# A change to a kernel

A Trainium2 kernel in raw Bass. Each change is traced through the code before it is run; then its result is given, and at the end why.

## The inputs

From the reference program:

~~~python
kernel_name = 'mk_gps_d1_gnn_r8_9af66a'
~~~

The reference program's inputs, by name, type and shape:

~~~text
x: float32 [12500, 256]
src: int32 [200000]
dst: int32 [200000]
edge_weight: float32 [200000]
L0_gnn_W_l: float32 [256, 256]
L0_gnn_b_l: float32 [256]
L0_gnn_W_r: float32 [256, 256]
L0_mix_Wq: float32 [256, 256]
L0_mix_Wk: float32 [256, 256]
L0_mix_Wv: float32 [256, 256]
L0_mix_Wm: float32 [256, 256]
L0_mix_W1: float32 [512, 512]
L0_mix_W2: float32 [512, 256]
L0_mix_g1: float32 [256]
L0_mix_b1: float32 [256]
L0_mix_g2: float32 [256]
L0_mix_b2: float32 [256]
L0_ffn_attention_mask: float32 [8, 1, 1, 512]
L0_ffn_wr: float32 [256, 1]
L0_ffn_br: float32 [1]
L0_ffn_w1: float32 [256, 1024]
L0_ffn_b1: float32 [1024]
L0_ffn_w2: float32 [1024, 256]
L0_ffn_b2: float32 [256]
~~~

## The kernel

This version passes the check below. Parts that the changes do not touch are left out, as marked.

~~~python
import numpy as np
import concourse.bass as bass
from concourse import mybir
from contextlib import ExitStack
f32 = mybir.dt.float32
f16 = mybir.dt.float16
f32r = mybir.dt.float32r
i32 = mybir.dt.int32
ALU = mybir.AluOpType
ACT = mybir.ActivationFunctionType
AX = mybir.AxisListType
P = 128
N, D, E = 12500, 256, 200000
NBLK = -(-N // P)
NPAD = NBLK * P
LASTROWS = N - (NBLK - 1) * P
NSUP = NBLK // 2
SB = 2 * P
TPG = 4
GE = TPG * P
KG, MG = 2, 6
NG = NSUP * (KG + MG)
RING = 6
# ... lines 24 to 26 left out
CH = -(-NG // P)
LASTC = FULLG - (CH - 1) * P
PADNODE = NPAD - 1
HEADS = 8
DH = D // HEADS
HPC = P // DH
LN_EPS, ATT_EPS = 1e-5, 1e-6
HF = 4 * D
KK = max(1, N // 2) - 1
# ... lines 36 to 47 stand in the diff
LNS, LNT = 4, 3
OHN = 4
GPAD = (NG * GE - E) // P
NBATCH = NBLK // BPB
LASTCUT = ((0, 4), (4, BPB))
GROW = 2 * D + 4
GRING, GBANKS, LRING = 4, 4, 3
GCH = 7
NFIRST = 30
GCOEF = 4
AGW = D + 1
assert NBLK % 2 == 0 and NSEL % 2 == 1 and NBLK % BPB == 0 and NBLK % PCH == 0 and NG * GE >= E and NG <= CH * P
assert NSUP % GCH == 0 and 0 < LASTC < P and KG * 3 == RING and MG == RING and MFULL % 2 == 0
def past(i, k):
    return not isinstance(i, int) or i >= k
# ... lines 63 to 77 left out
def alone(eng, stood):
    eng.sem_inc(stood, 1)
# ... lines 80 to 84 left out
    def link(self, ins):
        self.n += 1
        ins.then_inc(self.sem, 1)
        self.eng.wait_ge(self.sem, self.base + self.n)
def build(nc, x, src, dst, W_l, b_l, W_r, Wq, Wk, Wv, Wm, W1, W2, g1, b1, g2, b2, wr, br, w1, fb1, w2, fb2, out):
    ds = bass.ds
    ctx = ExitStack()
    with ctx:
        def sb(name, shape, dt=f32):
            return ctx.enter_context(nc.sbuf_tensor(name, shape, dt))
        def sem(name):
            return ctx.enter_context(nc.semaphore(name))
        xtab = nc.dram_tensor("xtab", (NPAD, 2 * D), f16, kind="Internal").ap()
        bounds_d = nc.dram_tensor("bounds_d", (CH * P, 2), i32, kind="Internal").ap()
# ... lines 99 to 107 left out
        def flat(v):
            return v.rearrange("p a b -> p (a b)")
# ... lines 110 to 117 left out
        gath_raw = sb("gath_raw", [P, RING * TPG * GROW // 2])
# ... lines 119 to 134 left out
        wtok = sb("wtok", [P, NBLK])
# ... lines 136 to 148 left out
        iotaf = sb("iotaf", [P, P])
        blkbase = sb("blkbase", [P, NBLK + 1])
        pcol = sb("pcol", [P, 1])
# ... lines 152 to 164 left out
        work = sb("work", [P, 7184])
# ... lines 166 to 168 left out
        def part(base, a, shape):
            n = int(np.prod(shape))
            v = base[:, a:a + n]
            if len(shape) == 2:
                v = v.rearrange("p (a b) -> p a b", a=shape[0])
            if len(shape) == 3:
                v = v.rearrange("p (a b c) -> p a b c", a=shape[0], b=shape[1])
            return v
        ps = ctx.enter_context(nc.psum_tensor("ps", [P, 8, 512], f32))
        BA, BB, BC, BD, BE, BF, BG = range(7)
# ... lines 179 to 181 left out
        def bank(b, shape=(2, 256)):
            return part(ps[:, b, :], 0, shape)
        cst = sem("cst")
        stood = sem("stood")
        wts_in = sem("wts_in")
        wlr_in = sem("wlr_in")
        ffw_in = sem("ffw_in")
# ... lines 189 to 216 left out
        grp_used = sem("grp_used")
# ... lines 218 to 280 left out
        base_out = sem("base_out")
        coef_set = sem("coef_set")
        coef_out = sem("coef_out")
        s_cnt = sem("s_cnt")
        s_tot = sem("s_tot")
        s_tab_set = sem("s_tab_set")
        s_in_col = sem("s_in_col")
        s_lane = sem("s_lane")
        s_a = sem("s_a")
        s_mm = sem("s_mm")
        s_idx = sem("s_idx")
        fstage = [sem(f"fstage{i}") for i in range(FSLOTS)]
        f_in = [sem(f"f_in{i}") for i in range(FSLOTS)]
        f_T_ps = sem("f_T_ps")
        f_wh = sem("f_wh")
        f_wl = sem("f_wl")
# ... lines 297 to 309 left out
        ln_t = [gath_raw[:, s * BPB * D:(s + 1) * BPB * D].bitcast(f16).rearrange("p (b c) -> p b c", c=2 * D)
# ... lines 311 to 315 left out
        kx = [part(work, 512 * s, (2, D)) for s in range(3)]
        kxn = part(work, 1536, (2, D))
        kxT = [part(work, 2048 + 512 * s, (2, SB)) for s in range(3)]
        kmin = part(work, 3584, (2, D))
        kk_s = part(work, 4096, (2, D))
        vaug = part(work, 4608, (2, 2, P + 1))
        qmin = part(work, 5136, (2, SB))
        qout = [part(work, 5648 + 512 * s, (2, SB)) for s in range(3)]
        mx = [part(work, 512 * s, (2, D)) for s in range(2)]
        mxT = [part(work, 1024 + 512 * s, (2, SB)) for s in range(2)]
        mq = [part(work, 2048 + 512 * s, (2, SB)) for s in range(2)]
        mmsgT = part(work, 3072, (2, SB))
        mynT = part(work, 3584, (2, SB))
        mmsg = myn = part(work, 4096, (2, D))
        mh1 = part(work, 4608, (4, SB))
        mr = [part(work, 5632 + 512 * s, (2, D)) for s in range(2)]
        gr = [part(work, 512 * s, (2, D)) for s in range(4)]
        glin = [part(lin_raw, 2 * D + 4 * D * s, (2, 2 * D)) for s in range(LRING)]
        gma = [part(work, 2048 + 512 * s, (2, D)) for s in range(2)]
        gaT = [part(work, 3072 + 512 * s, (2, SB)) for s in range(2)]
        gx = [agg[:, 2 * i:2 * i + 2, 0:D] for i in range(NSUP)]
        ident_r = lin_raw[:, 0:P]
        gkeep = gath_raw[:, 512 * GRING:512 * GRING + 2560]
        gmv = part(gkeep, 0, (NBLK, 2))
        gf, gb, gg, gdot, gve, grc = (gkeep[:, 256 + 128 * k:256 + 128 * k + NBLK] for k in range(6))
        gcoef = part(gkeep, 1024, (NBLK, GCOEF))
        gsum = gkeep[:, 1500:1501]
        gjunk = part(gkeep, 1536, (2, D))
        lin_h = [part(flat(wkv_s[:, :, :]), 512 * s, (2, D)).bitcast(f32r) for s in range(2)]
        lin_l = [wq_s[:, :, :], part(work, 6656, (2, D))]
        raw_i = work[0:1, 3584:3584 + 2 * NG].bitcast(i32)
        raw_f = work[0:1, 5648:5648 + 2 * NG].rearrange("o (g k) -> o g k", k=2)
        raw_c, raw_n = (work[0:1, a:a + NG - 1] for a in (6480, 5136))
# ... lines 349 to 371 stand in the diff
        frow = [part(pool2, 2048 + 1024 * k, (2, 2 * D)) for k in range(FSLOTS)]
        f_xh = [part(pool2r, 5120 + 512 * k, (2, SB)) for k in range(FSLOTS)]
        f_xl = [part(pool2r, 14848 + 512 * k, (2, SB)) for k in range(FSLOTS)]
        fo = [part(pool2, 6656 + 512 * k, (2, D)) for k in range(FSLOTS)]
        fh = part(pool2, 8192, (HF // P, SB))
        f_junk = part(pool2, 10240, (2, D))
        fw1_s = part(pool2, 10752, (2, HF))
        fw2_s = part(pool2, 10752 + 2 * HF, (HF // P, D))
        fh_h = part(pool2r, 16384, (HF // P, SB))
        fw1_h = part(pool2r, 20480, (2, HF))
        fw2_h = part(pool2r, 20480 + 2 * HF, (HF // P, D))
        fh_l = part(pool2r, 8192, (HF // P, SB))
        fw1_l = part(pool2r, 10752, (2, HF))
        fw2_l = part(pool2r, 10752 + 2 * HF, (HF // P, D))
        def seg_values(eng, etype, g0, n):
            table = bnd[0:1, :, :].rearrange("o g k -> o (g k)")
            ap = table[0:1, 3 * g0:3 * g0 + 3 * n] if isinstance(g0, int) else table[0:1, ds(g0 * 3, 3 * n)]
# ... lines 389 to 394 left out
        def m_first(i):
            return KG * NSUP + MG * i - (max(0, i - MFULL) if isinstance(i, int) else 0)
        def m_groups(i):
            return MG - 1 if isinstance(i, int) and i >= MFULL else MG
        def place(g):
            return g % RING, g // RING
        def m_place(i, t):
            if isinstance(i, int):
# ... lines 403 to 405 left out
        tail = list(range(NG - TAIL, NG))
# ... lines 407 to 409 left out
        later_loads = [(wm_s[:, :, :], Wm.rearrange("(k p) n -> p k n", p=P)),
                       (w1_s[:, :, :], W1.rearrange("(k p) n -> p k n", p=P)),
                       (w2_s[:, :, :], W2.rearrange("(k p) n -> p k n", p=P)),
                       (bl_s[:, :], b_l.unsqueeze(0).to_broadcast([P, D])),
                       (g2_s[:, :], g2.unsqueeze(0).to_broadcast([P, D])),
                       (b2_s[:, :], b2.unsqueeze(0).to_broadcast([P, D])),
                       (fb2_s[:, :], fb2.unsqueeze(0).to_broadcast([P, D])),
                       (wr_s[:, :], wr.rearrange("d o -> o d").to_broadcast([P, D])),
                       (br_s[:, :], br.unsqueeze(0).to_broadcast([P, 1])),
# ... lines 419 to 421 left out
        def bcast(v, n, w=D):
            return v.unsqueeze(1).to_broadcast([P, n, w])
        block = ctx.enter_context(nc.Block())
        @block.sync
        def _(e):
# ... lines 427 to 465 left out
            e.dma_start(raw_i, bounds_d[0:NG, :].rearrange("(o g) k -> o (g k)", o=1)).then_inc(bnd_in, 16)
# ... lines 467 to 469 left out
            def k_io(i, s, j):
# ... lines 471 to 475 left out
                e.dma_start(turned(xt_d, i), flat(kxT[s])).then_inc(xt_out[s], 16)
                e.wait_ge(k_Q, i + 1)
                e.dma_start(turned(q_d, i), flat(qout[s])).then_inc(q_out[s], 16)
# ... lines 479 to 483 left out
            def m_load(i, s):
                e.dma_start(mx[s], rows(x, 2 * i)).then_inc(m_x_in[s], 16)
                e.dma_start(flat(mq[s]), turned(q_d, i)).then_inc(m_q_in[s], 16)
            def m_load_xT(i, s):
                e.dma_start(flat(mxT[s]), turned(xt_d, i)).then_inc(m_xT_in[s], 16)
            m_load(0, 0)
            m_load_xT(0, 0)
            def l_store(i, s):
                e.wait_ge(l_lo, i + 1)
                to = turned(lin_d, i)
                e.dma_start(to[:, 0:2 * D], flat(lin_h[s].bitcast(f32))).then_inc(l_out[s], 16)
                e.dma_start(to[:, 2 * D:4 * D], flat(lin_l[s])).then_inc(l_out[s], 16)
            def m_io(i, s, j):
# ... lines 497 to 501 left out
                if past(i, 2):
                    e.wait_ge(m_r, i - 1)
                    e.dma_start(turned(r_d, i - 2), flat(mr[s])).then_inc(r_out[s], 16)
# ... lines 505 to 512 left out
            e.dma_start(turned(r_d, NSUP - 2), flat(mr[(NSUP - 2) % 2])).then_inc(r_out[(NSUP - 2) % 2], 16)
            def g_load(i):
                s = i % GRING
                e.dma_start(flat(gr[s]), turned(r_d, i)).then_inc(g_in[s], 16)
# ... lines 517 to 525 left out
            e.dma_start(turned(r_d, NSUP - 1), flat(mr[(NSUP - 1) % 2])).then_inc(r_out[(NSUP - 1) % 2], 16)
            def g_store(p):
                e.wait_ge(g_base, p + 1)
                e.dma_start(rows(out, 2 * p), gx[p]).then_inc(base_first if p < NFIRST else base_out, 16)
# ... lines 530 to 538 left out
            e.wait_ge(base_first, 16 * NFIRST)
            e.wait_ge(g_ma, NSUP)
            e.wait_ge(g_T_ps, NSUP)
            e.dma_start(fw1_s, w1.rearrange("(k p) n -> p k n", p=P)).then_inc(ffw_in, 16)
            e.dma_start(fw2_s, w2.rearrange("(k p) n -> p k n", p=P)).then_inc(ffw_in, 16)
            e.wait_ge(coef_set, 1)
            e.dma_start(coef_d.rearrange("(p b) k -> p (b k)", p=P), flat(gcoef)).then_inc(coef_out, 16)
# ... lines 546 to 548 left out
        def _(e):
# ... lines 550 to 559 left out
            e.affine_select(out=hm, in_=ones[:, :].rearrange("p (h d) -> p h d", d=DH), compare_op=ALU.is_ge, fill=0.0,
                            base=0, pattern=[[-DH, P // DH], [0, DH]], channel_multiplier=1).then_inc(cst, 1)
            e.wait_ge(cst, 5)
            e.affine_select(out=hm, in_=hm, compare_op=ALU.is_ge, fill=0.0,
                            base=DH - 1, pattern=[[DH, P // DH], [0, DH]], channel_multiplier=-1).then_inc(cst, 1)
            e.affine_select(out=lastvalid[:, :], in_=ones[:, 0:1], compare_op=ALU.is_gt, fill=0.0,
                            base=LASTROWS, pattern=[[0, 1]], channel_multiplier=-1).then_inc(cst, 1)
            e.iota(iotaf[:, :], pattern=[[1, P]], base=0, channel_multiplier=0,
# ... lines 568 to 570 left out
            e.iota(pcol[:, :], pattern=[[0, 1]], base=0, channel_multiplier=1,
# ... lines 572 to 582 left out
            for g in range(NG):
                s = g % RING
                if g >= RING:
                    e.wait_ge(grp_used, g - RING + 1)
                    alone(e, stood)
                for t in range(TPG):
                    if g * TPG + t >= NG * TPG - GPAD:
                        continue
                    e.indirect_dma_start(
                        out=gath[:, TPG * s + t, 0:2 * D], out_offset=None, in_=xtab[:, :],
                        in_offset=bass.IndirectOffsetOnAxis(ap=srcI[:, g, t:t + 1], axis=0)
# ... lines 594 to 598 left out
            for i in range(NSUP):
                if i >= LRING:
                    e.wait_ge(g_ps, i - LRING + 1)
                    alone(e, stood)
                e.dma_start(flat(glin[i % LRING]), turned(lin_d, i)).then_inc(lin_in[i % LRING], 16)
            e.wait_ge(s_idx, 1)
            e.wait_ge(base_first, 16 * NFIRST)
            e.wait_ge(base_out, 16 * (NSUP - NFIRST))
            e.wait_ge(coef_out, 16)
            def f_gather(i, s, n):
                c = sel_idx[:, ds(2 * i, n), :] if not isinstance(i, int) else sel_idx[:, 2 * i:2 * i + n, :]
                e.tensor_copy(fstg[s][:, 0:n, :], c).then_inc(fstage[s], 1)
            def f_io(i, s, j):
                end = isinstance(i, int) and i == FSTEPS - 1
                n, r = (1, LASTSEL) if end else (2, P)
# ... lines 614 to 629 stand in the diff
                e.wait_ge(f_o, i + 1)
                alone(e, stood)
                for u in range(n):
                    e.indirect_dma_start(out=out[:, :], in_=fo[s][0:r, u, :], in_offset=None,
                                         out_offset=bass.IndirectOffsetOnAxis(ap=fstg[s][0:r, u, 0:1], axis=0)
                                         ).then_inc(f_out[s], 16)
# ... lines 636 to 639 left out
        def _(e):
# ... lines 641 to 650 left out
            def ln_stats(m):
# ... lines 652 to 656 left out
                alone(e, stood)
# ... lines 658 to 662 left out
                v.reciprocal(ln_rc, ln_ve).then_inc(ln_var, 1)
            def ln_shift(m):
                e.wait_ge(ln_rstd, m + 1)
                c = slice(m * BPB, (m + 1) * BPB)
                v.scalar_tensor_tensor(out=nmr[:, c], in0=mv[:, :, 0], scalar=-1.0, in1=rstd[:, c],
                                       op0=ALU.mult, op1=ALU.mult).then_inc(ln_tab, 1)
            def ln_low(m):
                e.wait_ge(ln_hi, m + 1)
                t = ln_t[m % LNT]
                v.tensor_tensor(t[:, :, D:2 * D], ln_x[m], t[:, :, 0:D], ALU.subtract).then_inc(ln_lo, 1)
            def ln_low_last(m):
                t = ln_t[m % LNT]
                for h, (a, z) in enumerate(LASTCUT):
                    e.wait_ge(ln_hi, m + 1 + h)
                    v.tensor_tensor(t[:, a:z, D:2 * D], ln_x[m][:, a:z, :], t[:, a:z, 0:D], ALU.subtract).then_inc(ln_lo, 1)
            def dst_chunk(c):
                n = min(P, NG - c * P)
# ... lines 680 to 691 left out
            v.tensor_reduce(lo_hi[:, :, 0], edges_f[:, 1, :, :], AX.X, ALU.min).then_inc(bnd_found, 1)
            v.tensor_reduce(lo_hi[:, :, 1], edges_f[:, 1, :, :], AX.X, ALU.max).then_inc(bnd_found, 1)
# ... lines 694 to 704 left out
            v.tensor_scalar(res_s[:, :], rstd[:, :], 2.0, 1.0, ALU.mult, ALU.add).then_inc(res_set, 1)
            v.tensor_scalar(res_b[:, :], nmr[:, :], 2.0, None, ALU.mult).then_inc(res_set, 1)
# ... lines 707 to 712 left out
            for k in range(2):
                v.memset(ps[:, BG + k, 0:AGW], 0.0).then_inc(seg_added, 1)
            v.tensor_copy(ps[:, BF, 0:P], iotaf[:, :]).then_inc(iota_ps, 1)
# ... lines 716 to 733 left out
            def one_hot(g, b, p, columns):
                e.wait_ge(seg_done, p + 1)
                c = dsts[:, g * TPG:(g + 1) * TPG] if isinstance(g, int) else dsts[:, ds(g * TPG, TPG)]
                shape = [P, TPG, P]
                v.scalar_tensor_tensor(out=onehots[:, ds(p % OHN * TPG, TPG), :],
                                       in0=ps[:, columns:columns + 1, 0:P].to_broadcast(shape),
                                       scalar=blkbase[:, ds(b, 1)], in1=c.unsqueeze(2).to_broadcast(shape),
                                       op0=ALU.add, op1=ALU.is_equal).then_inc(oh_ready, 1)
            def add_before():
# ... lines 743 to 747 left out
                v.tensor_scalar(own_sum, nought[:, :].unsqueeze(1).to_broadcast([P, 1, AGW]), 1.0, None, ALU.mult).then_inc(seg_added, 1)
# ... lines 749 to 785 left out
            v.tensor_copy(ps[:, BA, 0:P], iotaf[:, :]).then_inc(iota_ps, 1)
# ... lines 787 to 798 left out
            def norm_stats(src, k, var_sem, base):
# ... lines 800 to 809 left out
                v.reciprocal(ln_c2[k], ln_v2[k]).then_inc(var_sem, 1)
# ... lines 811 to 819 left out
            def l_even(i, s, j):
# ... lines 821 to 823 left out
                v.tensor_tensor(lin_l[s], bank(BD), bcast(bl_s[:, :], 2), ALU.add).then_inc(l_ev, 1)
            def l_low(i, s):
                e.wait_ge(l_hi, i + 1)
                v.tensor_tensor(lin_l[s].bitcast(f32r), lin_l[s], lin_h[s].bitcast(f32), ALU.subtract).then_inc(l_lo, 1)
            def m_body(i, s, j):
# ... lines 829 to 840 left out
                for c in range(2):
                    a = c * (2 * P + HPC)
                    last = v.tensor_scalar(mden[:, :].rearrange("p (u c h) -> p u c h", u=2, c=2)[:, :, c, :],
                                           ps[:, BB:BC + 1, a:a + HPC], ATT_EPS, 1.0 / N, ALU.add, ALU.mult)
                own.link(last)
                own.link(v.reciprocal(mden[:, :], mden[:, :]))
                heads = (lambda t: t.rearrange("p u (h d) -> p u h d", d=DH))
                v.tensor_tensor(heads(mmsg), heads(ps[:, BB:BC + 1, HPC:HPC + D]),
                                mden[:, :].rearrange("p (u h) -> p u h", u=2).unsqueeze(3).to_broadcast([P, 2, HEADS, DH]),
                                ALU.mult).then_inc(m_msg, 1)
                seg(g0 + 1, BA, *spans[1])
# ... lines 852 to 855 left out
                for t in range(2, 4):
                    seg(g0 + t, BA, *spans[t])
                e.wait_ge(m_y_ps, i + 1)
                norm_stats(bank(BC), 0, m_v1, ch)
                seg(g0 + 4, BA, *spans[4])
                if past(i, 1):
                    l_even(i - 1, 1 - s, j - 1 + s)
                for t in range(5, m_groups(i)):
                    seg(g0 + t, BA, *spans[t])
# ... lines 865 to 868 left out
            for t, g in enumerate(tail):
                seg(g, BA, *seg_values(e, mybir.EngineType.DVE, g, 1)[0])
# ... lines 871 to 881 left out
            e.wait_ge(grp_used, NG)
# ... lines 883 to 885 left out
            add_before()
            k = e.snap(full)
            e.wait_ge(seg_added, k + 2)
            base = own_m + 10 * NSUP
            own.at(base)
# ... lines 891 to 904 stand in the diff
                e.wait_ge(g_in[i % GRING], 16 * (i // GRING) + 16)
                e.wait_ge(g_ps, i + 1)
                v.scalar_tensor_tensor(out=x, in0=bank(GP[i % GBANKS]), scalar=0.0, in1=gr[i % GRING],
                                       op0=ALU.max, op1=ALU.add).then_inc(g_s, 1)
                e.wait_ge(g_s, i + 1)
# ... lines 910 to 912 left out
                for u in range(2):
                    last = v.bn_aggr(gmv[:, 2 * i + u, :], ln_st[i % 2][:, u, :])
                own.link(last)
            def g_scale(q):
                b = slice(2 * GCH * q, 2 * GCH * q + 2 * GCH)
                own.link(v.tensor_scalar(gve[:, b], gmv[:, b, 1], LN_EPS, None, ALU.add))
                v.reciprocal(grc[:, b], gve[:, b]).then_inc(g_v, 1)
            def g_affine(q):
                b = slice(2 * GCH * q, 2 * GCH * q + 2 * GCH)
                e.wait_ge(g_f, q + 1)
                v.scalar_tensor_tensor(out=gb[:, b], in0=gmv[:, b, 0], scalar=-1.0, in1=gf[:, b], op0=ALU.mult, op1=ALU.mult)
                v.tensor_scalar(gg[:, b], gf[:, b], 1.0, None, ALU.add).then_inc(g_c, 1)
            def g_dot(i):
                for u in range(2):
                    last = v.tensor_tensor_reduce(out=gjunk[:, u, :], in0=gx[i][:, u, :], in1=wr_s[:, :], scale=1.0,
                                                  scalar=0.0, op0=ALU.mult, op1=ALU.add,
                                                  accum_out=gdot[:, 2 * i + u:2 * i + u + 1])
# ... lines 930 to 939 left out
            own.link(v.tensor_scalar(gsum, gsum, -1.0, None, ALU.mult))
            own.link(v.scalar_tensor_tensor(out=gdot, in0=gmv[:, :, 0], scalar=gsum, in1=gdot, op0=ALU.mult, op1=ALU.add))
            own.link(v.tensor_tensor(gdot, gdot, gf, ALU.mult))
            own.link(v.tensor_scalar(wtok[:, :], gdot, br_s[:, 0:1], None, ALU.add))
            lastw = wtok[:, NBLK - 1:NBLK]
            own.link(v.tensor_scalar(small[:, 0:1], lastvalid[:, :], 1.0, 3.4e38, ALU.subtract, ALU.mult))
# ... lines 946 to 997 stand in the diff
                e.wait_ge(s_tot, n + 1)
            ranked(NDIG + 1)
            own.link(v.tensor_scalar(s_left, ps[:, BA, 0:1], -1.0, float(KK), ALU.mult, ALU.add))
            own.link(v.scalar_tensor_tensor(out=s_ties, in0=ps[:, BC, 0:NBLK], scalar=s_left, in1=s_eq,
                                            op0=ALU.is_lt, op1=ALU.mult))
            v.tensor_tensor(s_sel, s_ties, s_gt, ALU.add).then_inc(s_cnt, 1)
            ranked(NDIG + 3)
            own.link(v.scalar_tensor_tensor(out=s_rk, in0=s_sel, scalar=-8192.0, in1=ps[:, BC, 0:NBLK],
                                            op0=ALU.mult, op1=ALU.add))
            v.tensor_scalar(s_rcol, s_rk, 7, None, ALU.arith_shift_right)
            own.link(v.tensor_scalar(s_rpos, s_rk, P - 1, None, ALU.bitwise_and))
            v.tensor_copy(s_col, s_rcol)
            own.link(v.tensor_copy(s_pos, s_rpos))
            for c in range(NPCH):
# ... lines 1012 to 1024 stand in the diff
            own.link(v.tensor_scalar(s_blk, ps[:, BD, NSEL:2 * NSEL], float(P), None, ALU.mult))
# ... lines 1026 to 1034 stand in the diff
                    e.wait_ge(f_h_ps, 4 * (i - FSLOTS + 1))
                v.tensor_tensor(f_xl[s], bank(BA), f_xh[s].bitcast(f32), ALU.subtract).then_inc(f_xT, 1)
            def f_norm(i, s, j):
                n = 1 if isinstance(i, int) and i == FSTEPS - 1 else 2
                e.wait_ge(f_in[s], 64 * j + 32 * n)
                for u in range(n):
                    last = v.tensor_scalar(frow[s][:, u, 0:D], frow[s][:, u, D:2 * D], fco[s][:, u, 0:1], fco[s][:, u, 1:2],
                                           ALU.subtract, ALU.mult)
# ... lines 1043 to 1048 stand in the diff
                    f_norm(i + 1, (s + 1) % FSLOTS, j + (s + 1) // FSLOTS)
                for h in range(4):
                    e.wait_ge(f_hh, 4 * i + h + 1)
                    c = slice(2 * h, 2 * h + 2)
                    v.tensor_tensor(fh_l[:, c, :], fh[:, c, :], fh_h[:, c, :].bitcast(f32), ALU.subtract).then_inc(f_h, 1)
                if not (isinstance(i, int) and i == FSTEPS - 1):
# ... lines 1055 to 1058 left out
                v.tensor_tensor(f_junk[:, 0:n, :], bank(BF)[:, 0:n, :], bcast(fb2_s[:, :], n), ALU.add).then_inc(f_yb, 1)
# ... lines 1060 to 1062 left out
                for u in range(n):
                    last = v.scalar_tensor_tensor(out=fo[s][:, u, :], in0=f_junk[:, u, :], scalar=fco[s][:, u, 2:3],
                                                  in1=frow[s][:, u, D:2 * D], op0=ALU.mult, op1=ALU.add)
# ... lines 1066 to 1068 left out
        def _(e):
            a = nc.scalar
            own = Chain(e, own_act)
            def src_chunk(c):
                n = min(P, NG - c * P)
                e.wait_ge(tr_ps, c + 1)
                a.activation(srcI[:, c * P:c * P + n, :],
                             bank(c % 8, (TPG, P)).rearrange("p t g -> p g t")[:, 0:n, :], ACT.Copy).then_inc(src_ev, 1)
# ... lines 1077 to 1079 left out
            def ln_norm(m, p, z):
                for k in range(p, z):
                    c = slice(m * BPB + k, m * BPB + k + 1)
                    last = a.activation(ln_x[m][:, k, :], ln_x[m][:, k, :], ACT.Identity, bias=nmr[:, c], scale=rstd[:, c])
                last.then_inc(ln_xn, 1)
            def ln_high(m, p, z, n):
                e.wait_ge(ln_xn, n)
                a.activation(ln_t[m % LNT][:, p:z, 0:D], ln_x[m][:, p:z, :], ACT.Copy).then_inc(ln_hi, 1)
# ... lines 1088 to 1116 left out
            a.activation(kxT[0], bank(BA), ACT.Copy).then_inc(k_xnT, 1)
            def k_body(i, s, j):
# ... lines 1119 to 1136 left out
                if more:
# ... lines 1138 to 1141 left out
                    a.activation(kxT[s1], bank(BA), ACT.Copy).then_inc(k_xnT, 1)
# ... lines 1143 to 1145 left out
            def m_relu(i):
                for h in range(2):
# ... lines 1148 to 1150 left out
                    a.activation(mh1[:, 2 * h:2 * h + 2, :], bank(BD + h), ACT.Relu).then_inc(m_h1, 1)
            def m_normed(to, of, k, base, done):
                own.at(base)
                own.link(a.activation(ln_f2[k], ln_c2[k], ACT.Sqrt))
                for u in range(2):
                    last = a.activation(ln_b2[k][:, u:u + 1], ln_ng[k][:, u:u + 1], ACT.Copy,
                                        scale=ln_f2[k][:, u:u + 1])
# ... lines 1158 to 1162 left out
            def l_high(i, s):
                e.wait_ge(l_ev, i + 1)
                a.activation(lin_h[s], lin_l[s], ACT.Copy).then_inc(l_hi, 1)
# ... lines 1166 to 1168 left out
            def m_body(i, s, j):
# ... lines 1170 to 1174 left out
                a.activation(mmsgT, bank(BB), ACT.Copy).then_inc(m_msgT, 1)
# ... lines 1176 to 1178 left out
                for c in range(2):
                    last = a.activation(mynT[:, c, :], bank(BB)[:, c, :], ACT.Identity,
                                        bias=b1_s[:, c:c + 1], scale=g1_s[:, c:c + 1])
# ... lines 1182 to 1185 left out
                for u in range(2):
                    k = 2 * i + u
                    c = slice(k, k + 1) if isinstance(k, int) else ds(k, 1)
                    last = a.activation(mr[s][:, u, :], mx[s][:, u, :], ACT.Identity, bias=res_b[:, c], scale=res_s[:, c])
# ... lines 1190 to 1195 left out
            a.activation(ident_r, ident[:, :], ACT.Copy).then_inc(g_id, 1)
            l_high(NSUP - 1, (NSUP - 1) % 2)
            m_norm2(NSUP - 1, 4 * NSUP - 2)
            def g_means(i, s):
                for u in range(2):
                    c = ds(2 * i + u, 1) if not isinstance(i, int) else slice(2 * i + u, 2 * i + u + 1)
                    last = a.activation(gma[s][:, u, :], agg[:, c, 0:D], ACT.Copy, scale=rcnt[:, c])
                last.then_inc(g_ma, 1)
            def g_turned(i, s):
# ... lines 1205 to 1207 left out
                a.activation(gaT[s], bank(G_T[s]), ACT.Copy).then_inc(g_aT, 1)
            def g_root(q):
                b = slice(2 * GCH * q, 2 * GCH * q + 2 * GCH)
                e.wait_ge(g_v, q + 1)
                a.activation(gf[:, b], grc[:, b], ACT.Sqrt).then_inc(g_f, 1)
            def g_out(p):
                e.wait_ge(g_c, p // GCH + 1)
                for u in range(2):
                    b = slice(2 * p + u, 2 * p + u + 1)
                    last = a.activation(gx[p][:, u, :], gx[p][:, u, :], ACT.Identity, bias=gb[:, b], scale=gg[:, b])
# ... lines 1218 to 1230 left out
                    g_means(i + 3, 1 - i % 2)
                if i % GCH == 1 and i > GCH:
                    g_root(i // GCH - 1)
                for p in base_rows(i, made):
                    g_out(p)
                    made += 1
# ... lines 1237 to 1251 stand in the diff
                    e.wait_ge(f_h_ps, 4 * (i - FSLOTS + 1))
                a.activation(f_xh[s], bank(BA), ACT.Copy).then_inc(f_xT_h, 1)
            f_copy(0, 0)
            def f_high(i, h):
                e.wait_ge(f_g, 4 * i + h + 1)
                a.activation(fh_h[:, 2 * h:2 * h + 2, :], fh[:, 2 * h:2 * h + 2, :], ACT.Copy).then_inc(f_hh, 1)
            def f_body(i, s, j):
# ... lines 1259 to 1267 left out
                if not (isinstance(i, int) and i == FSTEPS - 1):
# ... lines 1269 to 1271 left out
        def _(e):
# ... lines 1273 to 1299 left out
            def seg(slot, use, first, more, end):
                padded = max(0, (use * RING + slot + 1) * TPG - (NG * TPG - GPAD)) if isinstance(use, int) else 0
# ... lines 1302 to 1321 left out
                t.matmul(ps[0:1, ds(BG + k % 2, 1), USED_AT:USED_AT + 1], one, one, start=False, stop=True,
                         skip_group_check=True).then_inc(grp_used, 1)
# ... lines 1324 to 1329 left out
            transposes(BA, kxn).then_inc(k_xT_ps, 1)
# ... lines 1331 to 1339 left out
            def k_body(i, s, j):
# ... lines 1341 to 1355 left out
                if more:
                    e.wait_ge(k_xn, i + 2)
                    transposes(BA, kxn).then_inc(k_xT_ps, 1)
# ... lines 1359 to 1453 left out
            def g_linear(i):
# ... lines 1455 to 1458 left out
                for k in range(2):
                    t.matmul(flat(to), ident_r, glin[i % LRING][:, k, :], start=k == 0, stop=False, skip_group_check=True)
# ... lines 1461 to 1472 left out
                if i + 2 < NSUP:
                    g_turn(i + 2)
                g_linear(i + 1)
            e.wait_ge(s_tab_set, 1)
            for r in range(NDIG):
# ... lines 1478 to 1484 stand in the diff
                t.matmul(ps[0:NBLK, BB, 0:P], of, ones16, start=True, stop=True).then_inc(s_tot, 1)
                t.matmul(ps[:, BC, 0:NBLK], tri16, of, start=True, stop=False)
                e.wait_ge(s_cnt, n)
                t.matmul(ps[:, BC, 0:NBLK], s_held, tri16[0:NBLK, 0:NBLK], start=False, stop=True).then_inc(s_tot, 1)
            e.wait_ge(s_cnt, 2 * NDIG + 1)
            t.matmul(ps[:, BA, 0:1], ones[:, :], s_above, start=True, stop=True)
            rank_of(s_eq, 2 * NDIG + 2)
            e.wait_ge(s_cnt, 2 * NDIG + 3)
            rank_of(s_sel, 2 * NDIG + 4)
            for c in range(NPCH):
# ... lines 1495 to 1501 stand in the diff
            def f_T(i, s, j, n):
                e.wait_ge(f_ff, i + 1)
                if past(i, 1):
                    e.wait_ge(f_xT, i)
                for u in range(n):
                    for c in range(2):
                        last = t.transpose(bank(BA)[:, c, u * P:(u + 1) * P], frow[s][:, u, c * P:(c + 1) * P],
                                           ident[:, :])
                last.then_inc(f_T_ps, 1)
            f_T(0, 0, 0, 2)
            def split_products(to, left, right, start, stop):
# ... lines 1513 to 1519 stand in the diff
                e.wait_ge(f_xT, i + 1)
                for o_ in range(HF // P):
                    if past(i, 1) and o_ % 2 == 0:
                        e.wait_ge(f_g, 4 * i - 3 + o_ // 2)
                    for c in range(2):
                        cols = slice(o_ * P, (o_ + 1) * P)
                        last = split_products(bank(BB + o_ // 2)[:, o_ % 2, :],
                                              [w[:, c, cols] for w in (fw1_h, fw1_l)],
                                              [x_[s][:, c, :] for x_ in (f_xh, f_xl)], c == 0, c == 1)
                    if o_ % 2:
                        last.then_inc(f_h_ps, 1)
                if not end:
                    k = 1 if isinstance(i, int) and i == FSTEPS - 2 else 2
# ... lines 1533 to 1538 stand in the diff
                            e.wait_ge(f_h, 4 * i + c // 2 + 1)
                        last = split_products(bank(BF)[:, u, :], [h_[:, c, u * P:(u + 1) * P] for h_ in (fh_h, fh_l)],
                                              [w[:, c, :] for w in (fw2_h, fw2_l)], c == 0, c == HF // P - 1)
                last.then_inc(f_y_ps, 1)
            steps(e, f_body, FSTEPS, FSLOTS, 2)
_INS = {"x": "x", "src": "src", "dst": "dst", "W_l": "L0_gnn_W_l", "b_l": "L0_gnn_b_l", "W_r": "L0_gnn_W_r",
# ... lines 1545 to 1548 left out
def kernel(**inputs):
# ... lines 1550 to 1553 left out
    for name, key in _INS.items():
# ... lines 1555 to 1560 left out
        args[name] = nc.dram_tensor(f"{name}_in", a.shape, mybir.dt.from_np(a.dtype), kind="ExternalInput").ap()
# ... lines 1562 to 1565 left out
~~~

## The check

Each version is built for the chip and then run in the instruction-level simulator with its race detector on. The run must end, and the outputs must be finite and agree with the reference within bounds. A version can fail by a data race, a semaphore race, a deadlock, NaN or inf, wrong values, a read of memory that it has not written, or a refusal by the build. The simulator fills memory that was never written with NaN and refuses most reads of bytes that still belong to an earlier tile.

## Change 1, to the kernel above

~~~diff
--- before.py
+++ after.py
@@ -36,12 +36,11 @@
 NSEL = -(-KK // P)
 LASTSEL = KK - (NSEL - 1) * P
 DIGIT = 4
-HALFD = 16 // DIGIT
-NDIG = 2 * HALFD
+NDIG = 32 // DIGIT
 CAND = (1 << DIGIT) - 1
 PCH = 14
 NPCH = NBLK // PCH
-CHALF = (NPCH - NPCH // 2, NPCH // 2)
+CHALF = (NPCH // 2, NPCH - NPCH // 2)
 FSTEPS = -(-NSEL // 2)
 FSLOTS = 3
 BPB = 7
@@ -349,23 +348,28 @@
         pool2 = agg[:, :, :].rearrange("p b c -> p (b c)")
         pool2r = split_raw[:, :, :].rearrange("p b c -> p (b c)")
         topk = dstF[:, :, :].rearrange("p g t -> p (g t)")
-        s_tab = part(topk, 0, (HALFD, 16))[:, :, 0:CAND]
-        s_unit = part(topk, 64, (HALFD, 16))[:, :, 0:CAND]
-        s_cand, s_next, s_counts, s_got = (topk[:, a:a + CAND] for a in (128, 144, 160, 176))
-        s_found, s_prefix, s_left, s_above = (topk[:, a:a + 1] for a in (192, 193, 194, 195))
-        s_key, s_half = (topk[:, a:a + NBLK].bitcast(i32) for a in (300, 400))
-        s_hi, s_low, s_over, s_keys = (topk[:, a:a + NBLK] for a in (500, 600, 700, 800))
+        s_counts, s_got = (topk[:, a:a + CAND + 1] for a in (160, 176))
+        s_found, s_left, s_above = (topk[:, a:a + 1] for a in (192, 194, 195))
+        s_key, s_sign, s_nib = (topk[:, a:a + NBLK].bitcast(i32) for a in (300, 400, 500))
+        s_bits = topk[:, 800:800 + NBLK]
         s_rk, s_rcol, s_rpos = (topk[:, a:a + NBLK].bitcast(i32) for a in (900, 1000, 1100))
         s_blk, s_lan = (topk[:, a:a + NSEL] for a in (1200, 1264))
         topk16 = srcI[:, :, :].rearrange("p g t -> p (g t)").bitcast(f16)
-        iota16, tri16, ones16 = (topk16[:, a:a + P] for a in (0, 128, 256))
-        col16, blk16 = topk16[:, 384:384 + NSEL], topk16[:, 448:448 + NBLK]
+        tri16, ones16 = (topk16[:, a:a + P] for a in (128, 256))
+        blk16 = topk16[:, 448:448 + NBLK]
+        s_above_at, s_among = (topk16[:, a:a + NBLK] for a in (1472, 1584))
+        s_next = [topk16[:, a:a + NBLK] for a in (1696, 1808)]
+        s_dig = [topk16[:, 1920 + 112 * r:1920 + 112 * r + NBLK] for r in range(NDIG)]
+        rep16 = gath_raw[:, 0:2048].bitcast(f16)
+        cand_rep = part(rep16, 0, (CAND, NBLK))
+        lane_rep = part(rep16, 1472, (P, PCH))
+        col_rep = part(rep16, 3264, (NSEL, PCH))
         s_eq, s_gt, s_sel, s_ties = (topk16[:, a:a + NBLK] for a in (576, 704, 832, 960))
         s_col, s_pos = (topk16[:, a:a + NBLK] for a in (1088, 1216))
         s_held = topk16[0:NBLK, 1344:1344 + P]
         sel_idx = pool2[:, 1168:1168 + 2 * NSEL].bitcast(i32).rearrange("p (c k) -> p c k", k=2)
-        s_ge = work[:, 6144:6144 + NBLK * CAND // 2].bitcast(f16).rearrange("p (b k) -> p b k", k=CAND)
-        s_oh, s_is, s_pc = ([work[:, a + w * k:a + w * k + PCH * m // 2].bitcast(f16).rearrange("p (b m) -> p b m", b=PCH)
+        s_ge = work[:, 6144:6144 + NBLK * CAND // 2].bitcast(f16).rearrange("p (k b) -> p k b", k=CAND)
+        s_oh, s_is, s_pc = ([work[:, a + w * k:a + w * k + PCH * m // 2].bitcast(f16).rearrange("p (m b) -> p m b", b=PCH)
                              for k in range(2)] for a, w, m in ((0, 1024, P), (2048, 512, NSEL), (3072, 1024, 2 * NSEL)))
         fstg = [pool2[:, 1760 + 4 * k:1764 + 4 * k].bitcast(i32).rearrange("p (c k) -> p c k", k=2) for k in range(FSLOTS)]
         fco = [pool2[:, 1800 + 8 * k:1808 + 8 * k].rearrange("p (c k) -> p c k", k=GCOEF) for k in range(FSLOTS)]
@@ -614,16 +618,21 @@
                 if past(i, FSLOTS):
                     e.wait_ge(f_out[s], 32 * j)
                     alone(e, stood)
-                f_gather(i, s, n)
-                e.wait_ge(fstage[s], j + 1)
-                alone(e, stood)
+                lists = sel_idx[:, 2 * i:2 * i + n, :] if isinstance(i, int) else fstg[s]
+                if not isinstance(i, int):
+                    f_gather(i, s, n)
+                    e.wait_ge(fstage[s], j + 1)
+                    alone(e, stood)
                 for u in range(n):
                     e.indirect_dma_start(out=frow[s][0:r, u, D:2 * D], out_offset=None, in_=out[:, :],
-                                         in_offset=bass.IndirectOffsetOnAxis(ap=fstg[s][0:r, u, 0:1], axis=0)
+                                         in_offset=bass.IndirectOffsetOnAxis(ap=lists[0:r, u, 0:1], axis=0)
                                          ).then_inc(f_in[s], 16)
                     e.indirect_dma_start(out=fco[s][0:r, u, :], out_offset=None, in_=coef_d[:, :],
-                                         in_offset=bass.IndirectOffsetOnAxis(ap=fstg[s][0:r, u, 1:2], axis=0)
+                                         in_offset=bass.IndirectOffsetOnAxis(ap=lists[0:r, u, 1:2], axis=0)
                                          ).then_inc(f_in[s], 16)
+                if isinstance(i, int):
+                    f_gather(i, s, n)
+                    e.wait_ge(fstage[s], j + 1)
                 if past(i, 2):
                     scatter(i - 2, (s + 1) % FSLOTS, 2, P)
             def scatter(i, s, n, r):
@@ -891,14 +900,15 @@
             own.link(v.tensor_scalar(rcnt[:, :], agg[:, :, D], 1.0, None, ALU.max))
             v.reciprocal(rcnt[:, :], rcnt[:, :]).then_inc(agg_done, 1)
             v.tensor_reduce(gsum, wr_s[:, :], AX.X, ALU.add)
-            for r in range(HALFD):
-                step = float(1 << (16 - DIGIT * (r + 1)))
-                v.tensor_scalar(s_tab[:, r, :], iotaf[:, 1:CAND + 1], step, None, ALU.mult)
-                v.memset(s_unit[:, r, :], step)
-            v.tensor_copy(iota16, iotaf[:, :])
+            e.wait_ge(grp_used, NG)
+            def spread(ap, n, w):
+                return ap.unsqueeze(2).to_broadcast([P, n, w])
+            v.tensor_copy(cand_rep, spread(iotaf[:, 2:CAND + 2], CAND, NBLK))
+            v.tensor_copy(lane_rep, spread(iotaf[:, 0:P], P, PCH))
+            v.tensor_scalar(col_rep, spread(iotaf[:, 0:NSEL], NSEL, PCH), -64.0, None, ALU.add)
+            v.memset(s_counts[:, CAND:CAND + 1], 3.0e38)
             v.tensor_copy(tri16, tri[:, :])
             v.tensor_copy(ones16, ones[:, :])
-            v.tensor_scalar(col16, iotaf[:, 0:NSEL], -64.0, None, ALU.add)
             v.tensor_copy(blk16, iotaf[:, 0:NBLK]).then_inc(s_tab_set, 1)
             def g_sum(i):
                 x = gx[i]
@@ -946,52 +956,42 @@
             own.link(v.tensor_tensor(lastw, lastw, lastvalid[:, :], ALU.mult))
             own.link(v.tensor_tensor(lastw, lastw, small[:, 0:1], ALU.add))
             e.wait_ge(s_tab_set, 1)
-            own.link(v.tensor_scalar(s_hi, wtok[:, :], 0.0, None, ALU.add))
-            bits = s_hi.bitcast(i32)
-            own.link(v.tensor_scalar(s_half, bits, 31, -(1 << 31), ALU.arith_shift_right, ALU.bitwise_or))
-            own.link(v.tensor_tensor(s_key, bits, s_half, ALU.bitwise_xor))
-            own.link(v.tensor_scalar(s_half, s_key, 16, None, ALU.logical_shift_right))
-            v.tensor_scalar(s_key, s_key, 0xFFFF, None, ALU.bitwise_and)
-            own.link(v.tensor_copy(s_hi, s_half))
-            v.tensor_copy(s_low, s_key)
-            def coefficients():
-                v.tensor_copy(gcoef[:, :, 0], gmv[:, :, 0])
-                v.tensor_copy(gcoef[:, :, 2], wtok[:, :])
-                own.link(v.reciprocal(gve, gg))
-                v.tensor_tensor(gcoef[:, :, 1], gf, gve, ALU.mult).then_inc(coef_set, 1)
-            def search(keys, first):
-                v.memset(s_prefix, 0.0)
-                own.link(v.tensor_copy(s_cand, s_tab[:, 0, :]))
-                for r in range(HALFD):
-                    n = first + r
-                    for h in range(2):
-                        o, w = PCH * sum(CHALF[:h]), PCH * CHALF[h]
-                        v.tensor_tensor(s_ge[:, o:o + w, :], keys[:, o:o + w].unsqueeze(2).to_broadcast([P, w, CAND]),
-                                        bcast(s_cand, w, CAND), ALU.is_ge).then_inc(s_cnt, 1)
-                    if r + 1 < HALFD:
-                        v.tensor_scalar(s_next, s_tab[:, r + 1, :], s_prefix, None, ALU.add)
-                    if n == 0:
-                        coefficients()
-                    e.wait_ge(s_tot, n + 1)
-                    own.link(v.tensor_reduce(s_counts, part(ps[:, BA, :], 0, (PCH, CAND)).rearrange("p b k -> p k b"),
-                                             AX.X, ALU.add))
-                    own.link(v.tensor_scalar(s_got, s_counts, float(KK), None, ALU.is_ge, ALU.add,
-                                             accum_out=s_found))
-                    if r + 1 < HALFD:
-                        own.link(v.scalar_tensor_tensor(out=s_cand, in0=s_unit[:, r, :], scalar=s_found, in1=s_next,
-                                                        op0=ALU.mult, op1=ALU.add))
-                    own.link(v.scalar_tensor_tensor(out=s_prefix, in0=s_unit[:, r, 0:1], scalar=s_found, in1=s_prefix,
-                                                    op0=ALU.mult, op1=ALU.add))
-            search(s_hi, 0)
-            v.tensor_scalar(s_over, s_hi, s_prefix, 65536.0, ALU.is_gt, ALU.mult)
-            own.link(v.tensor_scalar(s_low, s_low, 1.0, None, ALU.add))
-            own.link(v.scalar_tensor_tensor(out=s_keys, in0=s_hi, scalar=s_prefix, in1=s_low,
-                                            op0=ALU.is_equal, op1=ALU.mult))
-            own.link(v.scalar_tensor_tensor(out=s_keys, in0=s_keys, scalar=-1.0, in1=s_over,
-                                            op0=ALU.add, op1=ALU.add))
-            search(s_keys, HALFD)
-            v.tensor_scalar(s_gt, s_keys, s_prefix, None, ALU.is_gt, ALU.add, accum_out=s_above)
-            v.tensor_scalar(s_eq, s_keys, s_prefix, None, ALU.is_equal).then_inc(s_cnt, 1)
+            own.link(v.tensor_scalar(s_bits, wtok[:, :], 0.0, None, ALU.add))
+            bits = s_bits.bitcast(i32)
+            own.link(v.tensor_scalar(s_sign, bits, 31, -(1 << 31), ALU.arith_shift_right, ALU.bitwise_or))
+            own.link(v.tensor_tensor(s_key, bits, s_sign, ALU.bitwise_xor))
+            def digit(r):
+                own.link(v.tensor_scalar(s_nib, s_key, 32 - DIGIT * (r + 1), CAND, ALU.logical_shift_right, ALU.bitwise_and))
+                own.link(v.tensor_scalar(s_dig[r], s_nib, 1.0, None, ALU.add))
+            def over(ap, n):
+                return ap.unsqueeze(1).to_broadcast([P, n, ap.shape[1]])
+            digit(0)
+            token = s_dig[0]
+            for r in range(NDIG):
+                for h in range(2):
+                    b = slice(PCH * sum(CHALF[:h]), PCH * sum(CHALF[:h + 1]))
+                    v.tensor_tensor(s_ge[:, :, b], over(token[:, b], CAND), cand_rep[:, :, b], ALU.is_ge).then_inc(s_cnt, 1)
+                if r + 1 < NDIG:
+                    digit(r + 1)
+                if r == 0:
+                    v.tensor_copy(gcoef[:, :, 0], gmv[:, :, 0])
+                if r == 1:
+                    v.tensor_copy(gcoef[:, :, 2], wtok[:, :])
+                if r == 2:
+                    own.link(v.reciprocal(gve, gg))
+                if r == 3:
+                    v.tensor_tensor(gcoef[:, :, 1], gf, gve, ALU.mult).then_inc(coef_set, 1)
+                e.wait_ge(s_tot, r + 1)
+                own.link(v.tensor_reduce(s_counts[:, 0:CAND], part(ps[:, BA, :], 0, (CAND, PCH)), AX.X, ALU.add))
+                own.link(v.tensor_scalar(s_got, s_counts, float(KK), None, ALU.is_ge, ALU.add, accum_out=s_found))
+                if r + 1 < NDIG:
+                    v.scalar_tensor_tensor(out=s_among, in0=token, scalar=s_found, in1=s_dig[r + 1],
+                                           op0=ALU.is_equal, op1=ALU.mult)
+                    own.link(v.tensor_scalar(s_above_at, token, s_found, 2.0 * (CAND + 1), ALU.is_gt, ALU.mult))
+                    token = s_next[r % 2]
+                    own.link(v.tensor_tensor(token, s_among, s_above_at, ALU.add))
+            v.tensor_scalar(s_gt, token, s_found, None, ALU.is_gt, ALU.add, accum_out=s_above)
+            v.tensor_scalar(s_eq, token, s_found, None, ALU.is_equal).then_inc(s_cnt, 1)
             def ranked(n):
                 e.wait_ge(s_tot, n)
                 v.tensor_copy(s_held, ps[0:NBLK, BB, 0:P]).then_inc(s_cnt, 1)
@@ -1012,13 +1012,12 @@
                 k, b = c % 2, slice(c * PCH, (c + 1) * PCH)
                 if c >= 2:
                     e.wait_ge(s_mm, c - 1)
-                v.tensor_tensor(s_is[k], bcast(col16, PCH, NSEL), s_col[:, b].unsqueeze(2).to_broadcast([P, PCH, NSEL]),
-                                ALU.is_equal).then_inc(s_in_col, 1)
-                v.tensor_tensor(s_oh[k], bcast(iota16, PCH, P), s_pos[:, b].unsqueeze(2).to_broadcast([P, PCH, P]),
-                                ALU.is_equal)
+                v.tensor_tensor(s_is[k], col_rep, over(s_col[:, b], NSEL), ALU.is_equal).then_inc(s_in_col, 1)
+                v.tensor_tensor(s_oh[k], lane_rep, over(s_pos[:, b], P), ALU.is_equal)
                 e.wait_ge(s_in_col, c + 1)
-                v.tensor_tensor(s_pc[k][:, :, NSEL:2 * NSEL], s_is[k], blk16[:, b].unsqueeze(2).to_broadcast([P, PCH, NSEL]),
-                                ALU.mult).then_inc(s_a, 1)
+                v.tensor_tensor(s_pc[k][:, NSEL:2 * NSEL, :], s_is[k], over(blk16[:, b], NSEL), ALU.mult).then_inc(s_a, 1)
+            e.wait_ge(f_wh, 1)
+            v.tensor_tensor(fw1_l, fw1_s, fw1_h.bitcast(f32), ALU.subtract).then_inc(f_wl, 1)
             e.wait_ge(s_mm, NPCH)
             e.wait_ge(base_first, 16 * NFIRST)
             e.wait_ge(base_out, 16 * (NSUP - NFIRST))
@@ -1026,9 +1025,6 @@
             v.tensor_scalar(s_lan, ps[:, BD, 0:NSEL], float(NBLK), None, ALU.mult)
             own.link(v.tensor_tensor(sel_idx[:, :, 0], s_blk, ps[:, BD, 0:NSEL], ALU.add))
             v.tensor_tensor(sel_idx[:, :, 1], s_lan, ps[:, BD, NSEL:2 * NSEL], ALU.add).then_inc(s_idx, 1)
-            e.wait_ge(f_wh, 2)
-            v.tensor_tensor(fw1_l, fw1_s, fw1_h.bitcast(f32), ALU.subtract).then_inc(f_wl, 1)
-            v.tensor_tensor(fw2_l, fw2_s, fw2_h.bitcast(f32), ALU.subtract).then_inc(f_wl, 1)
             def f_low_x(i, s):
                 e.wait_ge(f_xT_h, i + 1)
                 if past(i, FSLOTS):
@@ -1043,6 +1039,8 @@
                 last.then_inc(f_ff, 1)
             f_norm(0, 0, 0)
             f_low_x(0, 0)
+            e.wait_ge(f_wh, 2)
+            v.tensor_tensor(fw2_l, fw2_s, fw2_h.bitcast(f32), ALU.subtract).then_inc(f_wl, 1)
             def f_body(i, s, j):
                 n = 1 if isinstance(i, int) and i == FSTEPS - 1 else 2
                 if not (isinstance(i, int) and i == FSTEPS - 1):
@@ -1237,15 +1235,16 @@
             g_root(NSUP // GCH - 1)
             for p in range(made, NSUP):
                 g_out(p)
+            e.wait_ge(ffw_in, 32)
+            e.wait_ge(base_out, 16 * (NSUP - NFIRST))
+            a.activation(fw1_h, fw1_s, ACT.Copy).then_inc(f_wh, 1)
             for c in range(NPCH):
+                if c == NPCH // 2:
+                    a.activation(fw2_h, fw2_s, ACT.Copy).then_inc(f_wh, 1)
                 e.wait_ge(s_in_col, c + 1)
                 if c >= 2:
                     e.wait_ge(s_mm, c - 1)
-                a.activation(s_pc[c % 2][:, :, 0:NSEL], s_is[c % 2], ACT.Copy, scale=pcol[:, 0:1]).then_inc(s_lane, 1)
-            e.wait_ge(ffw_in, 32)
-            e.wait_ge(base_out, 16 * (NSUP - NFIRST))
-            a.activation(fw1_h, fw1_s, ACT.Copy).then_inc(f_wh, 1)
-            a.activation(fw2_h, fw2_s, ACT.Copy).then_inc(f_wh, 1)
+                a.activation(s_pc[c % 2][:, 0:NSEL, :], s_is[c % 2], ACT.Copy, scale=pcol[:, 0:1]).then_inc(s_lane, 1)
             def f_copy(i, s):
                 e.wait_ge(f_T_ps, i + 1)
                 if past(i, FSLOTS):
@@ -1478,7 +1477,7 @@
                 for c in range(NPCH):
                     if c in (0, CHALF[0]):
                         e.wait_ge(s_cnt, 2 * r + 1 + (c > 0))
-                    last = t.matmul(ps[:, BA, 0:PCH * CAND], ones16, flat(s_ge[:, c * PCH:(c + 1) * PCH, :]),
+                    last = t.matmul(part(ps[:, BA, :], 0, (CAND, PCH)), ones16, s_ge[:, :, c * PCH:(c + 1) * PCH],
                                     start=c == 0, stop=c == NPCH - 1)
                 last.then_inc(s_tot, 1)
             def rank_of(of, n):
@@ -1495,7 +1494,7 @@
                 e.wait_ge(s_a, c + 1)
                 e.wait_ge(s_lane, c + 1)
                 for k in range(PCH):
-                    last = t.matmul(ps[:, BD, 0:2 * NSEL], s_oh[c % 2][:, k, :], s_pc[c % 2][:, k, :],
+                    last = t.matmul(ps[:, BD, 0:2 * NSEL], s_oh[c % 2][:, :, k], s_pc[c % 2][:, :, k],
                                     start=c == 0 and k == 0, stop=c == NPCH - 1 and k == PCH - 1, skip_group_check=True)
                 last.then_inc(s_mm, 1)
             e.wait_ge(ffw_in, 32)
@@ -1513,7 +1512,7 @@
                 for k, (l, r) in enumerate(((0, 0), (0, 1), (1, 0))):
                     last = t.matmul(to, left[l], right[r], start=start and k == 0, stop=stop and k == 2)
                 return last
-            e.wait_ge(f_wl, 2)
+            e.wait_ge(f_wl, 1)
             def f_body(i, s, j):
                 end = isinstance(i, int) and i == FSTEPS - 1
                 n = 1 if end else 2
@@ -1533,6 +1532,8 @@
                     f_T(i + 1, (s + 1) % FSLOTS, j + (s + 1) // FSLOTS, k)
                 if past(i, 1):
                     e.wait_ge(f_yb, i)
+                else:
+                    e.wait_ge(f_wl, 2)
                 for u in range(n):
                     for c in range(HF // P):
                         if u == 0 and c % 2 == 0:
~~~

### Trace

1. Hunks in order.
 - Constants: `HALFD` goes, `NDIG` = 8, `CHALF` becomes (3, 4).
 - Views: new ones in `topk`, `topk16` and `gath_raw` (`rep16`); `s_ge`, `s_oh`, `s_is`, `s_pc` are transposed.
 - Pool `f_io`: for integer `i`, gathers index through `sel_idx`; the staging copy follows.
 - DVE setup: `cand_rep`, `lane_rep`, `col_rep` and a sentinel in `s_counts`, after a `grp_used` wait.
 - DVE search: one eight-round loop over 4-bit digits (`s_cnt`, `s_tot`, bank BA).
 - DVE packing: transposed operands; the `fw1_l` and `fw2_l` steps move.
 - ACT: `fw1_h` before the packing loop, `fw2_h` inside it.
 - PE: strided operands; `f_wl` waited for at 1, then 2.

2. Sizes. N = 12500 gives NBLK 98, NSUP 49, NG 392, KK 6249, NSEL 49, LASTSEL 105, NPCH 7, CAND 15, FSTEPS 25. `rep16` has 4096 halves: `cand_rep` 0–1470, `lane_rep` 1472–3264, `col_rep` 3264–3950. It ends at word 2048, where `gkeep` starts (512·4). In `topk16`, `s_held` ends at 1472, the new vectors run 1472–1570, 1584–1682, 1696–1794, 1808–1906, and `s_dig[7]` ends at 1920+784+98 = 2802. `srcI` takes index `g` up to 392 with 4 entries, so 3136 halves. In `topk`, `s_counts` is 160–176, `s_got` 176–192, `s_found` 192; the 98-word vectors at 300, 400, 500 and 800 are disjoint. Nothing overlaps or overruns.

3. Does `rep16` overwrite gather rows that PE still reads? Those bytes are ring slots. The added `e.wait_ge(grp_used, NG)` precedes `cand_rep`, and `grp_used` is incremented by PE matmuls after each group. The Trainium skill says MATMULs complete in program order, so all 392 groups are read by then, and their gathers had landed before that. `srcI` as a gather index is finished by the same count. `gr` lies in `work`, not here.

4. Digit search. `s_key` maps floats to ordered bits as before; `s_bits` adds 0.0 first. `digit(0)` shifts by 28 and masks with 15; `digit(7)` shifts by 0. `s_dig` is 1..16, exact in f16. Candidates are `iotaf[:, 2:17]` = 2..16. The sentinel 3e38 always passes `is_ge` 6249, so `s_found` = 1 + the number of candidates reached, which is the chosen digit plus 1. The reduce writes only `s_counts[:, 0:CAND]`, leaving the sentinel. The next token is 0 below, 1..16 among equals, 32 above; 32 exceeds every candidate, so counts include those above. After r = 7, `s_gt` and `s_eq` are taken from `s_next[0]` against the last `s_found`. This is the KK-th largest key: values are right.

5. Hazards in a round. `s_found` is linked before use as a scalar. `s_among` is unlinked, but the next instruction `s_above_at` is linked; the Trainium skill gives VectorE as a strict FIFO, and the read-after-write is made safe by that link's semaphore wait. `s_ge` for round r+1 is written after `e.wait_ge(s_tot, r + 1)`, so PE has read it. BA is overwritten only after `s_cnt` reaches 2(r+1)+1, which follows the linked reduce.

6. Semaphore counts. PE waits 2r+1 at c = 0 and 2r+2 at c = 3; DVE's first half covers blocks 0–42, chunks 0–2, and the second 42–98, chunks 3–6. r = 0: 1, 2; r = 4: 9, 10; r = 7: 15, 16. `s_eq` makes 17 = 2·NDIG+1. `s_tot` is 8 at the loop end, and `ranked(NDIG + 1)` continues. These agree.

7. Operand legality. Count matmuls write [128,15,14], 210 fp32 in one bank, from a moving view with row step 98; both have the same order. The reduce along X gives 15 counts. `s_oh[..][:, :, k]` is 128 columns at step 14, `s_pc[..][:, :, k]` 98 columns at step 14; partitions stay on dim 0. Sizes in `work` are unchanged: `s_ge` 735 words from 6144, `s_oh` 896 of 1024, `s_is` 343 of 512, `s_pc` 686 of 1024. `over(s_col[:, b], NSEL)` is [128,49,14], matching `col_rep`. Slower strides alter no value.

8. Packing. `s_is[k]` is rewritten at c ≥ 2 after `s_mm` reaches c−1. PE's matmul for c−2 itself waited for `s_a` and `s_lane`, covering ACT's read. The column value is (rank−8192)>>7 = col−64, and `col_rep` is iota−64. Both halves of `s_pc` use the same transposed layout in ACT, DVE and PE.

9. Does moving `fw1_h` forward hit live `agg` bytes? `split_raw`'s declaration is left out. If it shares `agg`'s bytes, words 20480–24576 are blocks 79 to 95, `gx[39..47]`, whose stores count in `base_out`. ACT still waits `base_out, 16 * (NSUP - NFIRST)` = 304 and `ffw_in, 32` before `fw1_h`. `fw1_l` may be in place over `fw1_s`; DVE waits `f_wh` 1 after ACT's read, and 2 for `fw2_l`. Separate memory would be safe too.

10. Can the new order lock? ACT waits for Sync's loads and stores. Sync's printed wait in that stretch on DVE is `coef_set`, raised at r = 3 before packing. If late stores were even behind it, DVE and PE reach r = 3 without ACT's `fw1_h`. Then ACT raises `f_wh` 1, packs 0–2, raises `f_wh` 2, packs 3–6. DVE waits 1 after its loop, and 2 after `f_low_x(0, 0)`, which needs only `f_T` and `f_copy`. PE runs `f_T(0, ...)` before `f_wl` 1, and waits 2 before the second product at i = 0. No cycle appears. Later steps follow that one in PE order, though the peeling inside `steps` is left out.

11. `coef_set`: gcoef column 0 at r = 0, 2 at r = 1, linked reciprocal at r = 2, column 1 with the increment at r = 3. FIFO order completes the earlier columns first.

12. Pool. For integer `i` the gathers read `sel_idx`, complete after `e.wait_ge(s_idx, 1)`. At i = 24 the slice is 48:49 with 105 rows. The later `f_gather` writes `fstg[s]`: for i ≥ 3 `f_out[s]` ≥ 32·j shows the old scatter done. `fstage` j+1 precedes any scatter that reads it. In a loop iteration the staged path is unchanged. Is a missing `alone` harmful? `alone` increments `stood`, which guards no data in printed lines; the waits remain before the DMAs. The Trainium skill does not say that a wait may not stand directly before a Pool DMA; the ordering is supplied by the waits.

13. Weighing: no printed line gives a fault. The riskiest new access is the DVE write of `cand_rep` into the gather ring, closed by `e.wait_ge(grp_used, NG)`; next is `fw1_h`, closed by the `base_out` wait. Left-out aliases and the role of `alone` leave some doubt. The forecast is a pass.

Verdict before the run: it passes the check (chance of passing: 83 in 100).

### Result

The version passed the check. It also gave the right result on a Trainium2 chip.

## Why change 1 passed

A near version failed with a semaphore race:

~~~text
SemaphoreRace: DVE (I-16850) waits for semaphore $237 f_in0 >= 32, which can be met by Pool (I-6234) (incremented it to 16), Pool (I-6237) (incremented it to 32) and also by Pool (I-6240) (incremented it to 48), Pool (I-6243) (incremented it to 64): on hardware the wait may pass after either.
~~~

From that version to this one (the hunks that bear on the fault; 2 others are left out):

~~~diff
--- before.py
+++ after.py
@@ -1012,4 +1017,6 @@
                 e.wait_ge(s_in_col, c + 1)
                 v.tensor_tensor(s_pc[k][:, NSEL:2 * NSEL, :], s_is[k], over(blk16[:, b], NSEL), ALU.mult).then_inc(s_a, 1)
+            e.wait_ge(f_wh, 1)
+            v.tensor_tensor(fw1_l, fw1_s, fw1_h.bitcast(f32), ALU.subtract).then_inc(f_wl, 1)
             e.wait_ge(s_mm, NPCH)
             e.wait_ge(base_first, 16 * NFIRST)
@@ -1019,7 +1026,4 @@
             own.link(v.tensor_tensor(sel_idx[:, :, 0], s_blk, ps[:, BD, 0:NSEL], ALU.add))
             v.tensor_tensor(sel_idx[:, :, 1], s_lan, ps[:, BD, NSEL:2 * NSEL], ALU.add).then_inc(s_idx, 1)
-            e.wait_ge(f_in[0], 32)
-            e.wait_ge(f_wh, 1)
-            v.tensor_tensor(fw1_l, fw1_s, fw1_h.bitcast(f32), ALU.subtract).then_inc(f_wl, 1)
             def f_low_x(i, s):
                 e.wait_ge(f_xT_h, i + 1)
~~~

The place that could most easily have broken is a DVE wait on `f_in[0]`. At `i` = 0 Pool issues four indirect DMAs on it, two per `u`, each adding 16.

The near version had `e.wait_ge(f_in[0], 32)` before the `fw1_l` subtract. The message says 32 can be met by I-6234 and I-6237 and also by I-6240 and I-6243, so the wait names no pair. The Trainium skill's DMA page gives the same rule: with DMAs in flight sharing one semaphore, engine completions of a later one can fill an earlier one's count.

This version drops that wait. `fw1_l` moves ahead of `e.wait_ge(s_mm, NPCH)`. Its operands are `fw1_s` and `fw1_h`, and `e.wait_ge(f_wh, 1)` covers ACT's write; the subtract reads nothing gathered, so the removed wait guarded no operand of it.

The remaining printed DVE wait on those gathers is `e.wait_ge(f_in[s], 64 * j + 32 * n)`. It asks 64 at `i` = 0, all four DMAs, and 64·8 + 32 = 544 at `i` = 24. Slot 0 gets no further DMA before `f_out[s]` reaches `32 * j`, and that scatter waits `f_o`, which likely follows `f_norm`; its increment is in left-out lines. That the old wait would have harmed a chip is not run.

The trace in hindsight. Steps 9, 10 and 12 decided most of it: the `f_wh` and `f_wl` order, and the gathers reading `sel_idx` after `s_idx`. The trace never counted `f_in`, whose thresholds of 64 and 544 are the totals issued so far; a wait on that semaphore is where the near version failed. Step 9 rested on the left-out `split_raw` declaration, step 10 on unseen Sync lines and `steps`, step 12 on the role of `alone`. The clean run shows no reported race or hang from these in that run; the chip result was right too.

To carry over. When a wait on a DMA semaphore is added or moved, compare its threshold with the sum of all increments that can have been issued on it by the time the wait passes, earlier rounds included, and accept a threshold below that total only if each increment it does not count is ordered after the wait or after the increments it counts.
